# A change to a kernel

A Trainium2 kernel in raw Bass. Each change is traced through the code before it is run; then its result is given, and at the end why.

## The inputs

From the reference program:

~~~python
kernel_name = 'mk_conv_preact_d1_conv_nchw256_r4_664ca6'
_drawn_inputs = setup_inputs
def setup_inputs(seed: int=0):
    np.random.seed(seed)
    _w = jnp.asarray
    def _rec_inputs():
        import jax
        import jax.numpy as jnp
        _gk = jax.random.key(seed)
        x = -0.0003929 + 0.9999 * jax.random.normal(jax.random.fold_in(_gk, 1), (16, 64, 16, 16), jnp.float32)
        return x
    x = _rec_inputs()
    def _L0_conv_setup():
        import jax, jax.numpy as jnp
        import numpy as np
        HEADS = 8
        DIM_HEAD = 16
        DIM = 64
        HIDDEN = HEADS * DIM_HEAD
        EPS = 1e-05
        def group_norm(x, w, b, groups, eps=EPS):
            B, C, H, W = x.shape
            xg = x.reshape(B, groups, C // groups, H, W)
            mu = xg.mean(axis=(2, 3, 4), keepdims=True)
            var = xg.var(axis=(2, 3, 4), keepdims=True)
            xg = (xg - mu) * jax.lax.rsqrt(var + eps)
            x = xg.reshape(B, C, H, W)
            return x * w[None, :, None, None] + b[None, :, None, None]
        key = jax.random.key(seed)
        ks = jax.random.split(key, 4)
        B, H, W = (16, 16, 16)
        x = jax.random.normal(ks[0], (B, DIM, H, W), dtype=jnp.float32)
        qkv_w = jax.random.normal(ks[1], (3 * HIDDEN, DIM), dtype=jnp.float32) * 0.02
        qkv_b = jnp.zeros((3 * HIDDEN,), dtype=jnp.float32)
        out_w = jax.random.normal(ks[2], (DIM, HIDDEN), dtype=jnp.float32) * 0.02
        out_b = jnp.zeros((DIM,), dtype=jnp.float32)
        gn1_w = jnp.ones((DIM,), dtype=jnp.float32)
        gn1_b = jnp.zeros((DIM,), dtype=jnp.float32)
        gn2_w = jnp.ones((DIM,), dtype=jnp.float32)
        gn2_b = jnp.zeros((DIM,), dtype=jnp.float32)
        return {'x': x, 'gn1_w': gn1_w, 'gn1_b': gn1_b, 'qkv_w': qkv_w, 'qkv_b': qkv_b, 'out_w': out_w, 'out_b': out_b, 'gn2_w': gn2_w, 'gn2_b': gn2_b}
    _L0_conv_all = _L0_conv_setup()
    _L0_conv_in = {k: v for k, v in _L0_conv_all.items() if k in ('gn1_w', 'gn1_b', 'qkv_w', 'qkv_b', 'out_w', 'out_b', 'gn2_w', 'gn2_b')}
    del _L0_conv_all
    return {'x': x, 'L0_conv_gn1_w': _L0_conv_in['gn1_w'], 'L0_conv_gn1_b': _L0_conv_in['gn1_b'], 'L0_conv_qkv_w': _L0_conv_in['qkv_w'], 'L0_conv_qkv_b': _L0_conv_in['qkv_b'], 'L0_conv_out_w': _L0_conv_in['out_w'], 'L0_conv_out_b': _L0_conv_in['out_b'], 'L0_conv_gn2_w': _L0_conv_in['gn2_w'], 'L0_conv_gn2_b': _L0_conv_in['gn2_b']}
def setup_inputs(seed=0):
    import zlib
    import numpy as np
    out = dict(_drawn_inputs(seed))
    spreads = {'L0_conv_gn1_w': (1.0, 0.6),
     'L0_conv_gn1_b': (0.0, 0.507),
     'L0_conv_qkv_b': (0.0, 0.1),
     'L0_conv_out_b': (0.0, 0.1),
     'L0_conv_gn2_w': (1.0, 0.2),
     'L0_conv_gn2_b': (0.0, 0.1)}
    factors = {'L0_conv_qkv_w': 3.233}
    for name, (base, spread) in spreads.items():
        noise = np.random.default_rng([zlib.crc32(name.encode()), seed]).standard_normal(out[name].shape)
        drawn = base * np.exp(spread * noise) if base else spread * noise
        out[name] = jnp.asarray(drawn.astype(out[name].dtype))
    for name, factor in factors.items():
        out[name] = (out[name] * factor).astype(out[name].dtype)
    return out
~~~

## The kernel

This version passes the check below. Parts that the changes do not touch are left out, as marked.

~~~python
import numpy as np
import concourse.bass as bass
import concourse.mybir as mybir
from contextlib import ExitStack
F32 = mybir.dt.float32
F32R = mybir.dt.float32r
ALU = mybir.AluOpType
ACT = mybir.ActivationFunctionType
AX = mybir.AxisListType
IMAGES, CHANNELS, SIDE = 16, 64, 16
PIX = SIDE * SIDE
HEADS, DIM = 8, 16
HIDDEN = HEADS * DIM
PAIRS = IMAGES // 2
P = 2 * CHANNELS
CHUNKS = PIX // 128
BLOCKS = 2 * CHUNKS
GROUPS = 32
GROUP_CH = CHANNELS // GROUPS
EPS = 1e-5
QSCALE = DIM ** -0.5
GROUPED = ((0, 1), (1, 3), (3, 5), (5, 8))
GN_STEPS = 6
# ... lines 24 to 31 stand in the diff
        def sb(name, shape, dt=F32):
            return ctx.enter_context(nc.sbuf_tensor(name, shape, dt))
        def sem(name):
            return ctx.enter_context(nc.semaphore(name))
        def bank(name, shape):
            return ctx.enter_context(nc.psum_tensor(name, shape, F32))
        x_sb = sb("x_sb", [P, PAIRS, PIX])
# ... lines 39 to 45 stand in the diff
        bsplit = sb("bsplit", [P, 3 * HIDDEN], F32R)
        ones = sb("ones", [P, 512], F32R)
        scales = sb("scales", [P, 512], F32R)
        xstat = sb("xstat", [P, PAIRS, 6])
        xmv = sb("xmv", [P, PAIRS, 2])
        dev = sb("dev", [P, PAIRS])
        dev2 = sb("dev2", [P, PAIRS])
        gvar = sb("gvar", [P, PAIRS])
        pow_in = sb("pow_in", [P, PAIRS, 2])
        rstd = sb("rstd", [P, PAIRS, 2])
        minus_half = sb("minus_half", [P, 2 * PAIRS])
        coef_a = sb("coef_a", [P, PAIRS])
        mean_a = sb("mean_a", [P, PAIRS])
        coef_b = sb("coef_b", [P, PAIRS])
        coef_p = sb("coef_p", [P, PAIRS])
        mean_r = sb("mean_r", [P, PAIRS])
        rest0 = sb("rest0", [P, PAIRS])
        xn = sb("xn", [P, 2, PIX])
        kmx = sb("kmx", [128, BLOCKS * HEADS])
        ek = sb("ek", [128, 2, BLOCKS * HIDDEN])
        tree = sb("tree", [128, BLOCKS * HEADS, 8])
        tree2 = sb("tree2", [128, BLOCKS * HEADS, 4])
        tree3 = sb("tree3", [128, BLOCKS * HEADS, 2])
        ks = sb("ks", [128, 2, BLOCKS * HEADS])
        rks = sb("rks", [128, BLOCKS * HEADS])
        vs = sb("vs", [128, 2, BLOCKS * HIDDEN])
        nqmax = sb("nqmax", [HIDDEN, 2, 2])
        eq = sb("eq", [HIDDEN, 2, 2, PIX])
# ... lines 74 to 124 stand in the diff
            if value > 0:
                eng.wait_ge(semaphore, value)
        def group_of(p):
            return next(g for g, (a, b) in enumerate(GROUPED) if p < b)
        def of(tensor, p):
            return tensor[:, p:p + 1]
        block = ctx.enter_context(nc.Block())
        @block.sync
        def _(sp):
            x_pair = x.rearrange("(p b) c n -> p (b c) n", b=2)
            o_pair = out.rearrange("(p b) c n -> p (b c) n", b=2)
            for n, (a, b) in enumerate(GROUPED):
                sp.dma_start(x_sb[:, a:b, :], x_pair[a:b].rearrange("p c n -> c p n")).then_inc(x_in[n], DMA)
            for p in range(PAIRS):
                sp.wait_ge(res_ready, p + 1)
                sp.dma_start(o_pair[p], res[:, p, :]).then_inc(stored, DMA)
            sp.wait_ge(stored, DMA * PAIRS)
        @block.gpsimd
        def _(pool):
            nc.gpsimd.memset(brow[:], 0.0).then_inc(b_zero, 1)
            nc.gpsimd.memset(minus_half[:], -0.5)
            nc.gpsimd.memset(ones[:].bitcast(F32), 1.0).then_inc(ones_ready, 1)
            nc.gpsimd.memset(scales[:].bitcast(F32), QSCALE).then_inc(ones_ready, 1)
# ... lines 148 to 154 left out
            def key_sums(p):
# ... lines 156 to 159 left out
                wait(pool, tree_step, 3 * p)
                e = ek[:, r, :].rearrange("p (g d) -> p g d", d=DIM)
                nc.gpsimd.tensor_tensor(tree[:], e[:, :, 0:8], e[:, :, 8:16], ALU.add).then_inc(tree_step, 1)
                pool.wait_ge(tree_step, 3 * p + 1)
                nc.gpsimd.tensor_tensor(tree2[:], tree[:, :, 0:4], tree[:, :, 4:8],
                                        ALU.add).then_inc(tree_step, 1)
                pool.wait_ge(tree_step, 3 * p + 2)
                wait(pool, ksum_ready, p)
                nc.gpsimd.tensor_tensor(tree3[:], tree2[:, :, 0:2], tree2[:, :, 2:4],
                                        ALU.add).then_inc(tree_step, 1)
                pool.wait_ge(tree_step, 3 * p + 3)
                wait(pool, rks_ready, p - 1)
                nc.gpsimd.tensor_tensor(ks[:, r, :], tree3[:, :, 0], tree3[:, :, 1],
                                        ALU.add).then_inc(ksum_ready, 1)
            def gn2_scale(p):
                if not there(p):
# ... lines 176 to 182 stand in the diff
                if not there(p):
                    return
                pool.wait_ge(coef_ready, group_of(p) + 1)
                nc.gpsimd.tensor_scalar(skip[:, p, :], x_sb[:, p, :], of(coef_p, p), of(rest0, p),
                                        ALU.mult, ALU.add).then_inc(skip_ready, 1)
            pool.wait_ge(par_in, DMA)
            group_rstd(0)
            group_rstd(1)
# ... lines 191 to 204 stand in the diff
            act.preload_act_table(ACT.Exp)
            def bias_high():
                act.wait_ge(b_in, DMA)
                nc.scalar.activation(bhigh[:], brow[:], ACT.Copy).then_inc(bhigh_ready, 1)
            def affine(p):
# ... lines 210 to 217 stand in the diff
                if not there(p):
                    return
                r = p % 2
                act.wait_ge(ksub_ready, p + 1)
                nc.scalar.activation(ek[:, r, :], ek[:, r, :], ACT.Exp).then_inc(kexp_ready, 1)
            def query_exp(p):
                if not there(p):
                    return
                r = p % 2
                act.wait_ge(qmax_ready, p + 1)
# ... lines 228 to 234 stand in the diff
            def fold_copy(p):
                if not there(p):
                    return
                r = p % 2
                act.wait_ge(fold_done, p + 1)
# ... lines 240 to 276 stand in the diff
                pe.wait_ge(xmv_ready, g + 1)
# ... lines 278 to 332 stand in the diff
                if not there(p):
# ... lines 334 to 406 stand in the diff
            def raw_stats(g):
                a, b = GROUPED[g]
                dve.wait_ge(x_in[g], DMA)
                for p in range(a, b):
                    nc.vector.bn_stats(xstat[:, p, :], x_sb[:, p, :]).then_inc(xstat_ready, 1)
            def channel_moments(g):
                a, b = GROUPED[g]
                for p in range(a, b):
                    dve.wait_ge(xstat_ready, p + 1)
                    ins = nc.vector.bn_aggr(xmv[:, p, :], xstat[:, p, :])
                ins.then_inc(xmv_ready, 1)
            def averages_of(g):
                a, b = GROUPED[g]
                return gavg_banks[g][:, 0:2 * (b - a)].rearrange("p (a t) -> p a t", t=2)
            def group_variance(g):
                a, b = GROUPED[g]
                avg, s = averages_of(g), GN_STEPS * g
                dve.wait_ge(gavg_done, g + 1)
                nc.vector.tensor_tensor(dev[:, a:b], xmv[:, a:b, 0], avg[:, :, 0],
                                        ALU.subtract).then_inc(gn_step, 1)
                dve.wait_ge(gn_step, s + 1)
                nc.vector.tensor_tensor(dev2[:, a:b], dev[:, a:b], dev[:, a:b], ALU.mult).then_inc(gn_step, 1)
                dve.wait_ge(gn_step, s + 2)
                nc.vector.tensor_tensor(gvar[:, a:b], dev2[:, a:b], avg[:, :, 1], ALU.add).then_inc(gn_step, 1)
                dve.wait_ge(gn_step, s + 3)
                nc.vector.tensor_scalar(pow_in[:, a:b, 0], gvar[:, a:b], EPS, None, ALU.add)
                nc.vector.tensor_scalar(pow_in[:, a:b, 1], gvar[:, a:b], 1.0 + EPS, EPS * EPS,
                                        ALU.mult, ALU.add).then_inc(pow_ready, 1)
            def group_coefficients(g):
                a, b = GROUPED[g]
                avg, s = averages_of(g), GN_STEPS * g
                dve.wait_ge(rstd_ready, g + 1)
                dve.wait_ge(par_in, DMA)
                nc.vector.tensor_scalar(coef_a[:, a:b], rstd[:, a:b, 1], par[:, GN1_W:GN1_W + 1], None,
                                        ALU.mult).then_inc(gn_step, 1)
                nc.vector.tensor_scalar(coef_p[:, a:b], rstd[:, a:b, 0], 1.0, None, ALU.add)
                nc.vector.tensor_tensor(mean_r[:, a:b], rstd[:, a:b, 0], avg[:, :, 0],
                                        ALU.mult).then_inc(gn_step, 1)
                dve.wait_ge(gn_step, s + 5)
                nc.vector.tensor_tensor(mean_a[:, a:b], coef_a[:, a:b], avg[:, :, 0],
                                        ALU.mult).then_inc(gn_step, 1)
                nc.vector.tensor_scalar(rest0[:, a:b], mean_r[:, a:b], -1.0, par[:, GN2_B:GN2_B + 1],
                                        ALU.mult, ALU.add)
                dve.wait_ge(gn_step, s + 6)
                nc.vector.tensor_scalar(coef_b[:, a:b], mean_a[:, a:b], -1.0, par[:, GN1_B:GN1_B + 1],
                                        ALU.mult, ALU.add).then_inc(coef_ready, 1)
# ... lines 453 to 458 stand in the diff
                                               scalar=par[:, LOW_ROW:LOW_ROW + 1], in1=brow[:],
                                               op0=ALU.mult, op1=ALU.add).then_inc(b_ready, 1)
            def spread(t):
                return t.rearrange("p (b g) -> p b g", b=BLOCKS).unsqueeze(3).broadcast_to(
# ... lines 463 to 488 stand in the diff
                    return
                dve.wait_ge(ksum_ready, p + 1)
                wait(dve, vs_ready, p)
                nc.vector.reciprocal(rks[:], ks[:, p % 2, :]).then_inc(rks_ready, 1)
            def last_key_sums():
                p = PAIRS - 1
                dve.wait_ge(kexp_ready, p + 1)
                dve.wait_ge(rks_ready, p - 1)
                nc.vector.tensor_reduce(ks[:, p % 2, :], ek[:, p % 2, :].rearrange("p (g d) -> p g d", d=DIM),
                                        AX.X, ALU.add).then_inc(ksum_ready, 1)
            def scale_values(p):
# ... lines 500 to 509 stand in the diff
                    return
                r = p % 2
                dve.wait_ge(qexp_ready, p + 1)
                wait(dve, fold_ready, p - 1)
# ... lines 514 to 572 stand in the diff
            channel_moments(0)
            group_variance(0)
            prepare_weights()
            raw_stats(1)
            channel_moments(1)
            group_coefficients(0)
            group_variance(1)
            prepare_bias()
            group_coefficients(1)
            raw_stats(2)
            channel_moments(2)
            key_max(0)
            group_variance(2)
            key_shift(0)
            query_max(0)
            group_coefficients(2)
# ... lines 589 to 641 stand in the diff
    from concourse.bass_utils import run_bass_kernel_spmd
    arr = {k: np.ascontiguousarray(v) for k, v in inputs.items()}
    c = np.arange(P)
    names = ("gn1_w", "gn1_b", "out_b", "gn2_w", "gn2_b")
    low_row = np.where(c % 64 < 32, 0.0, -1.0).astype(np.float32)
    params = np.stack([np.concatenate([arr["L0_conv_" + n]] * 2) for n in names] + [low_row], axis=1)
    group = (c[:, None] // GROUP_CH == c[None, :] // GROUP_CH) / GROUP_CH
    image = (c[:, None] // CHANNELS == c[None, :] // CHANNELS) / CHANNELS
    heads = c[:, None] // DIM == c[None, :] // DIM
    matrices = np.stack([np.eye(P) - image, image, heads], axis=1).astype(np.float32)
    data = {
        "x": arr["x"].reshape(IMAGES, CHANNELS, PIX),
        "params": np.concatenate([params, group.astype(np.float32)], axis=1),
        "weights": np.concatenate([np.concatenate([arr["L0_conv_qkv_w"].T] * 2), arr["L0_conv_out_w"].T], axis=1),
        "b_qkv": np.stack([arr["L0_conv_qkv_b"]] * 4),
# ... lines 657 to 661 left out
    out = nc.dram_tensor("out_dram", (IMAGES, CHANNELS, PIX), F32, kind="ExternalOutput").ap()
    attention_kernel(nc, *args, out)
    r = run_bass_kernel_spmd(nc, [{n + "_dram": a for n, a in data.items()}], core_ids=[0])
    return r.results[0]["out_dram"].reshape(IMAGES, CHANNELS, SIDE, SIDE)
~~~

## The check

Each version is built for the chip and then run in the instruction-level simulator with its race detector on. The run must end, and the outputs must be finite and agree with the reference within bounds. A version can fail by a data race, a semaphore race, a deadlock, NaN or inf, wrong values, a read of memory that it has not written, or a refusal by the build. The simulator fills memory that was never written with NaN and refuses most reads of bytes that still belong to an earlier tile. The race detector takes semaphore waits and drains, with what follows from them, as order. Queue order serves between TensorE's matmuls and transposes, except in the row-tile case below; on another engine it does not order a compute instruction's write after an earlier compute instruction's read, whatever the distance. It also counts as data races, when nothing orders them, two engines on one PSUM bank and 32-partition quadrant, reads included; two matmuls from different row tiles of one tiling mode into one bank and quadrant; and two Pool instructions in which different Q7 cores both read or both write the same 16 partitions, the cores being counted from each operand's start partition. A wait on an engine's compute instruction covers its earlier compute instructions. Most reads of SBUF or PSUM bytes last written under another tensor's name are refused, padding included.

## Change 1, to the kernel above

~~~diff
--- before.py
+++ after.py
@@ -24,8 +24,10 @@
 DMA = 16
 GN1_W, GN1_B, OUT_B, GN2_W, GN2_B, LOW_ROW, PARAMS = range(7)
 CENTER, AVG_IMAGE, HEAD_MASK, MATRICES = range(4)
-Q, K, V = (slice(n * HIDDEN, (n + 1) * HIDDEN) for n in range(3))
-WARM = (5, 6, 2, 2, 4, 2)
+Q, KV = slice(0, HIDDEN), slice(HIDDEN, 3 * HIDDEN)
+FOLDS = CHANNELS + 1
+IMAGE_SIZE = CHANNELS * PIX
+WARM = (5, 6, 2, 2, 4)
 def attention_kernel(nc, x, params, weights, b_qkv, matrices, out):
     ctx = ExitStack()
     with ctx:
@@ -39,7 +41,7 @@
         par_avg = sb("par_avg", [P, PARAMS + P])
         par, avg_group = par_avg[:, 0:PARAMS], par_avg[:, PARAMS:PARAMS + P]
         mats = sb("mats", [P, MATRICES, P])
-        w_all = sb("w_all", [P, 3 * HIDDEN + CHANNELS])
+        w_all = sb("w_all", [P, 3 * HIDDEN + FOLDS])
         w_f, wo_sb = w_all[:, 0:3 * HIDDEN], w_all[:, 3 * HIDDEN:]
         brow = sb("brow", [P, 3 * HIDDEN])
         bhigh = sb("bhigh", [P, 3 * HIDDEN], F32R)
@@ -74,51 +76,50 @@
         qs = sb("qs", [HIDDEN, 2, 2])
         rq = sb("rq", [HIDDEN, 2, 2])
         ctxm = sb("ctxm", [HIDDEN, 2, HIDDEN])
-        fold = sb("fold", [HIDDEN, 2, 2, CHANNELS])
-        ostat = sb("ostat", [P, 6])
-        omv = sb("omv", [P, 2, 2])
-        cdev = sb("cdev", [P, 2])
-        msq = sb("msq", [P, 2])
+        fold = sb("fold", [HIDDEN, 2, 2, FOLDS])
+        obc = sb("obc", [P, 1])
+        nb = sb("nb", [P, 2])
+        oc = sb("oc", [P, 2, PIX])
+        osq = sb("osq", [P, PIX])
+        ssq = sb("ssq", [P, 2])
         ve = sb("ve", [P, 2])
         orstd = sb("orstd", [P, 2])
-        obc = sb("obc", [P, 1])
-        tm = sb("tm", [P, 2])
-        tt = sb("tt", [P, 2, PIX])
+        coef_o = sb("coef_o", [P, 2])
         skip = sb("skip", [P, PAIRS, PIX])
         res = sb("res", [P, PAIRS, PIX])
-        k_ps = [bank(f"k_ps{u}", [128, BLOCKS, HEADS, DIM]) for u in range(2)]
-        v_ps = [bank(f"v_ps{u}", [128, BLOCKS, HEADS, DIM]) for u in range(2)]
-        q_ps = bank("q_ps", [128, 2, PIX])
-        c_ps = bank("c_ps", [128, 512])
+        kv_ps = [bank(f"kv_ps{u}", [128, 2, CHUNKS, 2, HEADS, DIM]) for u in range(2)]
+        q_ps = bank("q_ps", [128, 2, 2, PIX])
         o_ps = [bank(f"o_ps{u}", [128, 512]) for u in range(2)]
         MEAN, VAR = PIX, PIX + 1
-        ctx_ps = c_ps[:, 0:2 * HIDDEN]
-        fold_ps = c_ps[:, 2 * HIDDEN:2 * HIDDEN + 2 * CHANNELS]
         gavg_banks = (o_ps[0], o_ps[1]) * 2
         x_in = [sem(f"x_in{n}") for n in range(len(GROUPED))]
         par_in, mats_in, w_in, b_in = (sem(n) for n in ("par_in", "mats_in", "w_in", "b_in"))
         b_zero, ones_ready = sem("b_zero"), sem("ones_ready")
         w_ready, bhigh_ready, b_ready = sem("w_ready"), sem("bhigh_ready"), sem("b_ready")
+        wsum_step, wsum_ready = sem("wsum_step"), sem("wsum_ready")
         obc_done, obc_ready = sem("obc_done"), sem("obc_ready")
         xstat_ready, xmv_ready, gavg_done = sem("xstat_ready"), sem("xmv_ready"), sem("gavg_done")
         gn_step, pow_ready, rstd_ready = sem("gn_step"), sem("pow_ready"), sem("rstd_ready")
         coef_ready, xn_ready = sem("coef_ready"), sem("xn_ready")
-        k0_done, v1_done, q1_done = sem("k0_done"), sem("v1_done"), sem("q1_done")
-        k_done, v_done, q_done = sem("k_done"), sem("v_done"), sem("q_done")
+        kv_done = [sem(f"kv_done{n}") for n in range(2)]
+        q_done = [sem(f"q_done{n}") for n in range(2)]
         kmax_ready, ksub_ready, kexp_ready = sem("kmax_ready"), sem("ksub_ready"), sem("kexp_ready")
         tree_step = sem("tree_step")
         ksum_ready, rks_ready, vs_ready = sem("ksum_ready"), sem("rks_ready"), sem("vs_ready")
         qmax_ready, qexp_ready, rq_ready = sem("qmax_ready"), sem("qexp_ready"), sem("rq_ready")
         ctx_done, ctxm_ready, fold_done, fold_ready = (
             sem("ctx_done"), sem("ctxm_ready"), sem("fold_done"), sem("fold_ready"))
-        out_done, ostat_ready, omv_ready = sem("out_done"), sem("ostat_ready"), sem("omv_ready")
-        cen_done, cdev_ready, msq_ready = sem("cen_done"), sem("cdev_ready"), sem("msq_ready")
-        var_done, ve_ready, gn2_ready = sem("var_done"), sem("ve_ready"), sem("gn2_ready")
-        tm_ready, tt_ready = sem("tm_ready"), sem("tt_ready")
+        mean_done, out_done, nb_ready = sem("mean_done"), sem("out_done"), sem("nb_ready")
+        ssq_ready, oc_ready, var_done = sem("ssq_ready"), sem("oc_ready"), sem("var_done")
+        ve_ready, gn2_ready, coef_o_ready = sem("ve_ready"), sem("gn2_ready"), sem("coef_o_ready")
         skip_ready, res_ready = sem("skip_ready"), sem("res_ready")
         stored = sem("stored")
         def rows(image):
             return slice(image * CHANNELS, (image + 1) * CHANNELS)
+        def folded(image):
+            return slice(image * FOLDS, (image + 1) * FOLDS)
+        def context_of(r):
+            return o_ps[r][:, PIX:PIX + 2 * HIDDEN].rearrange("p (i d) -> p i d", i=2)
         def there(p):
             return 0 <= p < PAIRS
         def wait(eng, semaphore, value):
@@ -176,7 +177,7 @@
                     return
                 r = p % 2
                 pool.wait_ge(ve_ready, p + 1)
-                wait(pool, res_ready, p - 1)
+                wait(pool, coef_o_ready, p - 1)
                 nc.gpsimd.tensor_tensor(orstd[:, r:r + 1], ve[:, r:r + 1], minus_half[:, 0:1],
                                         ALU.pow).then_inc(gn2_ready, 1)
             def residual(p):
@@ -191,14 +192,18 @@
             group_rstd(2)
             key_sums(0)
             group_rstd(3)
-            for i in range(1, PAIRS + 3):
+            for i in range(1, PAIRS):
                 gn2_scale(i - 3)
+                residual(i - 1)
                 key_sums(i)
-                residual(i - 1)
+            gn2_scale(PAIRS - 3)
+            residual(PAIRS - 1)
+            gn2_scale(PAIRS - 2)
+            gn2_scale(PAIRS - 1)
         @block.scalar
         def _(act):
             act.dma_start(par_avg[:], params).then_inc(par_in, DMA)
-            act.dma_start(w_all[:], weights).then_inc(w_in, DMA)
+            act.dma_start(w_all[:, 0:3 * HIDDEN + CHANNELS], weights).then_inc(w_in, DMA)
             act.wait_ge(b_zero, 1)
             act.dma_start(brow[0:97:32, :], b_qkv).then_inc(b_in, DMA)
             act.dma_start(mats[:], matrices).then_inc(mats_in, DMA)
@@ -210,8 +215,9 @@
                 if not there(p):
                     return
                 act.wait_ge(coef_ready, group_of(p) + 1)
-                wait(act, k_done, p - 1)
-                wait(act, q_done, p - 1)
+                for image in range(2):
+                    wait(act, kv_done[image], p - 1)
+                    wait(act, q_done[image], p - 1)
                 nc.scalar.activation(xn[:, p % 2, :], x_sb[:, p, :], ACT.Identity, bias=of(coef_b, p),
                                      scale=of(coef_a, p)).then_inc(xn_ready, 1)
             def key_exp(p):
@@ -228,7 +234,7 @@
                 wait(act, out_done, p - 1)
                 wait(act, rq_ready, p - 1)
                 for image in range(2):
-                    last = nc.scalar.activation(eq[:, r, image, :], q_ps[:, image, :], ACT.Exp,
+                    last = nc.scalar.activation(eq[:, r, image, :], q_ps[:, image, 0, :], ACT.Exp,
                                                 bias=nqmax[:, r, image:image + 1],
                                                 accum_out=qs[:, r, image:image + 1])
                 last.then_inc(qexp_ready, 1)
@@ -240,37 +246,48 @@
                 act.wait_ge(rq_ready, p + 1)
                 wait(act, out_done, p - 1)
                 for image in range(2):
-                    last = nc.scalar.activation(fold[:, r, image, :],
-                                                fold_ps[:, image * CHANNELS:(image + 1) * CHANNELS],
+                    last = nc.scalar.activation(fold[:, r, image, :], o_ps[r][:, folded(image)],
                                                 ACT.Copy, scale=rq[:, r, image:image + 1])
                 last.then_inc(fold_ready, 1)
-            def shift_output(p):
-                if not there(p):
-                    return
-                r = p % 2
-                act.wait_ge(ve_ready, p + 1)
-                act.wait_ge(tm_ready, p + 1)
+            def squares(p):
+                if not there(p):
+                    return
+                r = p % 2
+                act.wait_ge(out_done, p + 1)
+                act.wait_ge(nb_ready, p + 1)
+                wait(act, var_done, p - 1)
+                nc.scalar.activation(osq[:], o_ps[r][:, 0:PIX], ACT.Square, bias=of(nb, r),
+                                     accum_out=of(ssq, r)).then_inc(ssq_ready, 1)
+            def centred(p):
+                if not there(p):
+                    return
+                r = p % 2
                 wait(act, res_ready, p - 1)
-                nc.scalar.activation(tt[:, r, :], o_ps[r][:, 0:PIX], ACT.Identity, bias=tm[:, r:r + 1],
-                                     scale=par[:, GN2_W:GN2_W + 1]).then_inc(tt_ready, 1)
+                nc.scalar.activation(oc[:, r, :], o_ps[r][:, 0:PIX], ACT.Identity,
+                                     bias=of(nb, r)).then_inc(oc_ready, 1)
             affine(0)
             bias_high()
             affine(1)
-            for i in range(0, PAIRS):
-                shift_output(i - 3)
+            key_exp(0)
+            query_exp(0)
+            for i in range(1, PAIRS):
+                fold_copy(i - 2)
+                affine(i + 1)
+                squares(i - 2)
+                centred(i - 2)
                 key_exp(i)
-                affine(i + 2)
                 query_exp(i)
-                fold_copy(i - 1)
+            fold_copy(PAIRS - 2)
+            squares(PAIRS - 2)
+            centred(PAIRS - 2)
             fold_copy(PAIRS - 1)
-            shift_output(PAIRS - 3)
-            shift_output(PAIRS - 2)
-            shift_output(PAIRS - 1)
+            squares(PAIRS - 1)
+            centred(PAIRS - 1)
         @block.tensor
         def _(pe):
-            def warm_up(count):
+            def warm_up(count, to):
                 for n in range(count):
-                    nc.tensor.matmul(c_ps[:], ones[:, 0:128], ones[:], start=True, stop=True,
+                    nc.tensor.matmul(to, ones[:, 0:128], ones[:], start=True, stop=True,
                                      skip_group_check=True)
             def group_average(g):
                 a, b = GROUPED[g]
@@ -278,55 +295,46 @@
                 wait(pe, coef_ready, g - 1)
                 nc.tensor.matmul(gavg_banks[g][:, 0:2 * (b - a)], avg_group,
                                  xmv[:, a:b, :], start=True, stop=True).then_inc(gavg_done, 1)
-            def bias(to, image, columns):
-                nc.tensor.matmul(to[:], ones[rows(image), 0:128],
-                                 bsplit[rows(image), columns].unsqueeze(1).broadcast_to(
-                                     [CHANNELS, BLOCKS, HIDDEN]),
-                                 start=True, stop=False, skip_group_check=True)
-            def pixels_by(to, p, image, columns, last):
-                r = p % 2
+            def keys_values(p):
+                if not there(p):
+                    return
+                r = p % 2
+                pe.wait_ge(xn_ready, p + 1)
+                wait(pe, vs_ready, p - 1)
+                for image in range(2):
+                    nc.tensor.matmul(kv_ps[r][:, image, :, :, :, :], ones[rows(image), 0:128],
+                                     bsplit[rows(image), KV].unsqueeze(1).broadcast_to(
+                                         [CHANNELS, CHUNKS, 2 * HIDDEN]),
+                                     start=True, stop=False, skip_group_check=True)
                 for chunk in range(CHUNKS):
-                    ins = nc.tensor.matmul(to[:, image * CHUNKS + chunk, :, :],
-                                           xn[rows(image), r, chunk * 128:(chunk + 1) * 128],
-                                           w_f[rows(image), columns], start=False,
-                                           stop=(last and chunk == CHUNKS - 1), skip_group_check=True)
-                return ins
-            def queries_of(p, image, last):
-                return nc.tensor.matmul(q_ps[:, image, :], w_f[rows(image), Q], xn[rows(image), p % 2, :],
-                                        start=False, stop=last, skip_group_check=True)
-            def keys_values_queries(p):
-                if not there(p):
-                    return
-                r = p % 2
-                pe.wait_ge(xn_ready, p + 1)
-                wait(pe, ksub_ready, p - 1)
-                bias(k_ps[r], 0, K)
-                wait(pe, vs_ready, p - 1)
-                bias(v_ps[r], 1, V)
-                pixels_by(k_ps[r], p, 0, K, False).then_inc(k0_done, 1)
-                pixels_by(v_ps[r], p, 1, V, False).then_inc(v1_done, 1)
+                    for image in range(2):
+                        ins = nc.tensor.matmul(kv_ps[r][:, image, chunk, :, :, :],
+                                               xn[rows(image), r, chunk * 128:(chunk + 1) * 128],
+                                               w_f[rows(image), KV], start=False, stop=(chunk == CHUNKS - 1),
+                                               skip_group_check=True)
+                        if chunk == CHUNKS - 1:
+                            ins.then_inc(kv_done[image], 1)
+            def queries(p):
+                if not there(p):
+                    return
+                r = p % 2
                 wait(pe, qexp_ready, p)
-                nc.tensor.matmul(q_ps[:, :, :], bsplit[rows(1), Q],
-                                 scales[rows(1), :].rearrange("p (i n) -> p i n", i=2), start=True, stop=False,
-                                 skip_group_check=True)
-                queries_of(p, 1, False).then_inc(q1_done, 1)
-                pe.wait_ge(v1_done, p + 1)
-                pixels_by(v_ps[r], p, 0, V, True).then_inc(v_done, 1)
-                pe.wait_ge(k0_done, p + 1)
-                pixels_by(k_ps[r], p, 1, K, True).then_inc(k_done, 1)
-                pe.wait_ge(q1_done, p + 1)
-                queries_of(p, 0, True).then_inc(q_done, 1)
+                for image in range(2):
+                    nc.tensor.matmul(q_ps[:, image, 0, :], bsplit[rows(image), Q], scales[rows(image), 0:PIX],
+                                     start=True, stop=False, skip_group_check=True)
+                for image in range(2):
+                    nc.tensor.matmul(q_ps[:, image, 0, :], w_f[rows(image), Q], xn[rows(image), r, :],
+                                     start=False, stop=True, skip_group_check=True).then_inc(q_done[image], 1)
             def context(p):
                 if not there(p):
                     return
                 r = p % 2
                 pe.wait_ge(vs_ready, p + 1)
-                wait(pe, fold_ready, p)
+                wait(pe, oc_ready, p - 1)
                 for blk in range(BLOCKS):
                     image, chunk = divmod(blk, CHUNKS)
                     cols = slice(blk * HIDDEN, (blk + 1) * HIDDEN)
-                    ins = nc.tensor.matmul(ctx_ps[:, image * HIDDEN:(image + 1) * HIDDEN],
-                                           vs[:, r, cols], ek[:, r, cols],
+                    ins = nc.tensor.matmul(context_of(r)[:, image, :], vs[:, r, cols], ek[:, r, cols],
                                            start=(blk == 0), stop=(chunk == CHUNKS - 1), skip_group_check=True)
                 ins.then_inc(ctx_done, 1)
             def folds(p):
@@ -334,73 +342,77 @@
                     return
                 pe.wait_ge(ctxm_ready, p + 1)
                 for image in range(2):
-                    ins = nc.tensor.matmul(fold_ps[:, image * CHANNELS:(image + 1) * CHANNELS],
-                                           ctxm[:, image, :], wo_sb[:], start=False, stop=True,
+                    ins = nc.tensor.matmul(o_ps[p % 2][:, folded(image)], ctxm[:, image, :], wo_sb,
+                                           start=(image == 0), stop=True, skip_group_check=True)
+                ins.then_inc(fold_done, 1)
+            def means(p):
+                if not there(p):
+                    return
+                r = p % 2
+                pe.wait_ge(fold_ready, p + 1)
+                for image in range(2):
+                    ins = nc.tensor.matmul(o_ps[r][rows(image), MEAN:MEAN + 1],
+                                           qs[:, r, image:image + 1].broadcast_to([HIDDEN, CHANNELS]),
+                                           fold[:, r, image, CHANNELS:FOLDS], start=True, stop=True,
                                            skip_group_check=True)
-                ins.then_inc(fold_done, 1)
+                ins.then_inc(mean_done, 1)
             def outputs(p):
                 if not there(p):
                     return
                 r = p % 2
                 pe.wait_ge(fold_ready, p + 1)
                 pe.wait_ge(qexp_ready, p + 1)
-                wait(pe, tt_ready, p - 1)
-                for image in range(2):
-                    ins = nc.tensor.matmul(o_ps[r][rows(image), 0:PIX],
-                                           fold[:, r, image, :], eq[:, r, image, :], start=True, stop=True)
+                for image in range(2):
+                    ins = nc.tensor.matmul(o_ps[r][rows(image), 0:PIX], fold[:, r, image, 0:CHANNELS],
+                                           eq[:, r, image, :], start=True, stop=True, skip_group_check=True)
                 ins.then_inc(out_done, 1)
-            def centre(p):
-                if not there(p):
-                    return
-                r = p % 2
-                pe.wait_ge(omv_ready, p + 1)
-                nc.tensor.matmul(o_ps[r][:, MEAN:MEAN + 1], mats[:, CENTER, :], omv[:, r, 0:1],
-                                 start=True, stop=True).then_inc(cen_done, 1)
             def variance(p):
                 if not there(p):
                     return
                 r = p % 2
-                pe.wait_ge(msq_ready, p + 1)
-                nc.tensor.matmul(o_ps[r][:, VAR:VAR + 1], mats[:, AVG_IMAGE, :], msq[:, r:r + 1],
-                                 start=True, stop=True).then_inc(var_done, 1)
+                pe.wait_ge(ssq_ready, p + 1)
+                pe.wait_ge(oc_ready, p + 1)
+                nc.tensor.matmul(o_ps[r][:, VAR:VAR + 1], mats[:, AVG_IMAGE, :], of(ssq, r),
+                                 start=True, stop=True, skip_group_check=True).then_inc(var_done, 1)
+            early = kv_ps[1][:, 0, :, :, :, :]
             pe.wait_ge(ones_ready, 2)
-            warm_up(WARM[0])
+            warm_up(WARM[0], early)
             pe.wait_ge(par_in, DMA)
             group_average(0)
-            warm_up(WARM[1])
+            warm_up(WARM[1], early)
             group_average(1)
             pe.wait_ge(w_ready, 1)
             pe.wait_ge(b_ready, 1)
-            keys_values_queries(0)
+            keys_values(0)
+            queries(0)
             group_average(2)
-            warm_up(WARM[2])
-            keys_values_queries(1)
+            warm_up(WARM[2], early)
+            keys_values(1)
             group_average(3)
             pe.wait_ge(mats_in, DMA)
             pe.wait_ge(coef_ready, 3)
             nc.tensor.matmul(o_ps[0][:, 0:1], mats[:, CENTER, :], par[:, OUT_B:OUT_B + 1],
                              start=True, stop=True).then_inc(obc_done, 1)
-            warm_up(WARM[4])
-            context(0)
-            keys_values_queries(2)
-            folds(0)
+            queries(1)
+            pe.wait_ge(obc_ready, 1)
+            warm_up(WARM[4], o_ps[0][:])
             pe.wait_ge(coef_ready, len(GROUPED))
-            pe.wait_ge(obc_ready, 1)
-            for i in range(2, PAIRS):
-                variance(i - 3)
+            pe.wait_ge(wsum_ready, 1)
+            for i in range(1, PAIRS):
+                means(i - 2)
                 outputs(i - 2)
                 context(i - 1)
-                keys_values_queries(i + 1)
+                variance(i - 2)
+                keys_values(i + 1)
                 folds(i - 1)
-                centre(i - 2)
+                queries(i + 1)
+            means(PAIRS - 2)
             outputs(PAIRS - 2)
             context(PAIRS - 1)
-            centre(PAIRS - 2)
+            variance(PAIRS - 2)
             folds(PAIRS - 1)
-            variance(PAIRS - 3)
-            variance(PAIRS - 2)
+            means(PAIRS - 1)
             outputs(PAIRS - 1)
-            centre(PAIRS - 1)
             variance(PAIRS - 1)
         @block.vector
         def _(dve):
@@ -453,6 +465,13 @@
             def prepare_weights():
                 dve.wait_ge(w_in, DMA)
                 nc.vector.tensor_scalar(w_f[:, Q], w_f[:, Q], QSCALE, None, ALU.mult).then_inc(w_ready, 1)
+            def sum_output_weights():
+                nc.vector.tensor_reduce(wo_sb[:, CHANNELS:FOLDS], wo_sb[:, 0:CHANNELS], AX.X,
+                                        ALU.add).then_inc(wsum_step, 1)
+            def mean_output_weights():
+                dve.wait_ge(wsum_step, 1)
+                nc.vector.tensor_scalar(wo_sb[:, CHANNELS:FOLDS], wo_sb[:, CHANNELS:FOLDS], 1.0 / IMAGE_SIZE,
+                                        None, ALU.mult).then_inc(wsum_ready, 1)
             def prepare_bias():
                 dve.wait_ge(bhigh_ready, 1)
                 nc.vector.scalar_tensor_tensor(out=bsplit[:], in0=bhigh[:].bitcast(F32),
@@ -463,26 +482,30 @@
                     [128, BLOCKS, HEADS, DIM])
             def per_head(t):
                 return t.rearrange("p (b g d) -> p b g d", b=BLOCKS, g=HEADS)
+            def half_of(p, n):
+                return kv_ps[p % 2][:].rearrange("p i c t g d -> p (i c) t g d")[:, :, n, :, :]
             def key_max(p):
                 if not there(p):
                     return
-                dve.wait_ge(k_done, p + 1)
+                for image in range(2):
+                    dve.wait_ge(kv_done[image], p + 1)
                 wait(dve, ksub_ready, p)
-                nc.vector.tensor_reduce(kmx[:], k_ps[p % 2][:], AX.X, ALU.max).then_inc(kmax_ready, 1)
+                nc.vector.tensor_reduce(kmx[:], half_of(p, 0), AX.X, ALU.max).then_inc(kmax_ready, 1)
             def key_shift(p):
                 if not there(p):
                     return
                 r = p % 2
                 dve.wait_ge(kmax_ready, p + 1)
                 wait(dve, ctx_done, p - 1)
-                nc.vector.tensor_tensor(per_head(ek[:, r, :]), k_ps[r][:], spread(kmx[:]),
+                nc.vector.tensor_tensor(per_head(ek[:, r, :]), half_of(p, 0), spread(kmx[:]),
                                         ALU.subtract).then_inc(ksub_ready, 1)
             def query_max(p):
                 if not there(p):
                     return
-                dve.wait_ge(q_done, p + 1)
+                for image in range(2):
+                    dve.wait_ge(q_done[image], p + 1)
                 wait(dve, qexp_ready, p - 1)
-                nc.vector.tensor_reduce(nqmax[:, p % 2, :], q_ps[:, :, :], AX.X, ALU.max,
+                nc.vector.tensor_reduce(nqmax[:, p % 2, :], q_ps[:, :, 0, :], AX.X, ALU.max,
                                         negate=True).then_inc(qmax_ready, 1)
             def key_norm(p):
                 if not there(p):
@@ -500,10 +523,9 @@
                 if not there(p):
                     return
                 r = p % 2
-                dve.wait_ge(v_done, p + 1)
                 dve.wait_ge(rks_ready, p + 1)
                 wait(dve, ctx_done, p - 1)
-                nc.vector.tensor_tensor(per_head(vs[:, r, :]), v_ps[r][:], spread(rks[:]),
+                nc.vector.tensor_tensor(per_head(vs[:, r, :]), half_of(p, 1), spread(rks[:]),
                                         ALU.mult).then_inc(vs_ready, 1)
             def mask_context(p):
                 if not there(p):
@@ -514,59 +536,44 @@
                 nc.vector.reciprocal(rq[:, r, :], qs[:, r, :]).then_inc(rq_ready, 1)
                 dve.wait_ge(ctx_done, p + 1)
                 wait(dve, fold_done, p)
-                nc.vector.tensor_tensor(ctxm[:], ctx_ps.rearrange("p (i d) -> p i d", i=2),
+                nc.vector.tensor_tensor(ctxm[:], context_of(r),
                                         mats[:, HEAD_MASK, :].unsqueeze(1).broadcast_to([P, 2, HIDDEN]),
                                         ALU.mult).then_inc(ctxm_ready, 1)
-            def output_stats(p):
-                if not there(p):
-                    return
-                dve.wait_ge(out_done, p + 1)
-                wait(dve, omv_ready, p)
-                nc.vector.bn_stats(ostat[:], o_ps[p % 2][:, 0:PIX]).then_inc(ostat_ready, 1)
-            def output_moments(p):
-                if not there(p):
-                    return
-                dve.wait_ge(ostat_ready, p + 1)
-                wait(dve, msq_ready, p - 1)
-                wait(dve, cen_done, p - 1)
-                nc.vector.bn_aggr(omv[:, p % 2, :], ostat[:]).then_inc(omv_ready, 1)
-            def deviation(p):
+            def output_bias():
+                dve.wait_ge(obc_done, 1)
+                nc.vector.tensor_copy(obc[:], o_ps[0][:, 0:1]).then_inc(obc_ready, 1)
+            def minus_mean(p):
                 if not there(p):
                     return
                 r = p % 2
                 wait(dve, obc_ready, 1)
-                dve.wait_ge(cen_done, p + 1)
-                nc.vector.tensor_tensor(cdev[:, r:r + 1], o_ps[r][:, MEAN:MEAN + 1], obc[:],
-                                        ALU.add).then_inc(cdev_ready, 1)
-            def squared_deviation(p):
-                if not there(p):
-                    return
-                r = p % 2
-                dve.wait_ge(cdev_ready, p + 1)
-                wait(dve, var_done, p - 1)
-                nc.vector.scalar_tensor_tensor(out=msq[:, r:r + 1], in0=cdev[:, r:r + 1],
-                                               scalar=cdev[:, r:r + 1], in1=omv[:, r, 1:2],
-                                               op0=ALU.mult, op1=ALU.add).then_inc(msq_ready, 1)
-                wait(dve, tt_ready, p - 1)
-                nc.vector.scalar_tensor_tensor(out=tm[:, r:r + 1], in0=cdev[:, r:r + 1],
-                                               scalar=omv[:, r, 0:1], in1=par[:, GN2_W:GN2_W + 1],
-                                               op0=ALU.subtract, op1=ALU.mult).then_inc(tm_ready, 1)
+                dve.wait_ge(mean_done, p + 1)
+                wait(dve, oc_ready, p - 1)
+                nc.vector.tensor_tensor(of(nb, r), obc[:], o_ps[r][:, MEAN:MEAN + 1],
+                                        ALU.subtract).then_inc(nb_ready, 1)
             def variance_eps(p):
                 if not there(p):
                     return
                 r = p % 2
                 dve.wait_ge(var_done, p + 1)
                 wait(dve, gn2_ready, p - 1)
-                nc.vector.tensor_scalar(ve[:, r:r + 1], o_ps[r][:, VAR:VAR + 1], EPS, None,
+                nc.vector.tensor_scalar(of(ve, r), o_ps[r][:, VAR:VAR + 1], 1.0 / PIX, EPS, ALU.mult,
                                         ALU.add).then_inc(ve_ready, 1)
+            def output_scale(p):
+                if not there(p):
+                    return
+                r = p % 2
+                dve.wait_ge(gn2_ready, p + 1)
+                nc.vector.tensor_scalar(of(coef_o, r), of(orstd, r), par[:, GN2_W:GN2_W + 1], None,
+                                        ALU.mult).then_inc(coef_o_ready, 1)
             def finish(p):
                 if not there(p):
                     return
                 r = p % 2
-                dve.wait_ge(tt_ready, p + 1)
+                dve.wait_ge(coef_o_ready, p + 1)
+                dve.wait_ge(oc_ready, p + 1)
                 dve.wait_ge(skip_ready, p + 1)
-                dve.wait_ge(gn2_ready, p + 1)
-                nc.vector.scalar_tensor_tensor(out=res[:, p, :], in0=tt[:, r, :], scalar=orstd[:, r:r + 1],
+                nc.vector.scalar_tensor_tensor(out=res[:, p, :], in0=oc[:, r, :], scalar=of(coef_o, r),
                                                in1=skip[:, p, :], op0=ALU.mult,
                                                op1=ALU.add).then_inc(res_ready, 1)
             raw_stats(0)
@@ -589,53 +596,50 @@
             raw_stats(3)
             channel_moments(3)
             key_max(1)
+            output_bias()
             key_norm(0)
             group_variance(3)
             scale_values(0)
             key_shift(1)
             query_max(1)
-            dve.wait_ge(obc_done, 1)
-            nc.vector.tensor_copy(obc[:], o_ps[0][:, 0:1]).then_inc(obc_ready, 1)
+            sum_output_weights()
+            group_coefficients(3)
+            mean_output_weights()
             mask_context(0)
-            group_coefficients(3)
-            for i in range(2, PAIRS):
+            for i in range(2, PAIRS - 1):
                 key_max(i)
-                deviation(i - 3)
                 key_norm(i - 1)
-                squared_deviation(i - 3)
+                minus_mean(i - 2)
                 scale_values(i - 1)
-                variance_eps(i - 3)
                 key_shift(i)
                 query_max(i)
-                if i == PAIRS - 1:
-                    mask_context(i - 1)
-                    last_key_sums()
-                    output_stats(i - 2)
-                    output_moments(i - 2)
-                    break
-                output_stats(i - 2)
+                variance_eps(i - 2)
+                output_scale(i - 3)
                 mask_context(i - 1)
                 finish(i - 3)
-                output_moments(i - 2)
+            key_max(PAIRS - 1)
+            key_norm(PAIRS - 2)
+            minus_mean(PAIRS - 3)
+            scale_values(PAIRS - 2)
+            key_shift(PAIRS - 1)
+            query_max(PAIRS - 1)
+            variance_eps(PAIRS - 3)
+            mask_context(PAIRS - 2)
+            last_key_sums()
+            output_scale(PAIRS - 4)
             key_norm(PAIRS - 1)
             scale_values(PAIRS - 1)
-            output_stats(PAIRS - 2)
-            output_moments(PAIRS - 2)
+            minus_mean(PAIRS - 2)
             finish(PAIRS - 4)
+            output_scale(PAIRS - 3)
             mask_context(PAIRS - 1)
-            deviation(PAIRS - 3)
-            squared_deviation(PAIRS - 3)
-            deviation(PAIRS - 2)
-            squared_deviation(PAIRS - 2)
-            variance_eps(PAIRS - 3)
+            finish(PAIRS - 3)
             variance_eps(PAIRS - 2)
-            finish(PAIRS - 3)
-            output_stats(PAIRS - 1)
-            output_moments(PAIRS - 1)
+            minus_mean(PAIRS - 1)
+            output_scale(PAIRS - 2)
             finish(PAIRS - 2)
-            deviation(PAIRS - 1)
-            squared_deviation(PAIRS - 1)
             variance_eps(PAIRS - 1)
+            output_scale(PAIRS - 1)
             finish(PAIRS - 1)
 def kernel(**inputs):
     import concourse.bacc as bacc
~~~

### Trace

1. Hunks in order.
- Slices: `Q`, `KV`, `FOLDS`=65, a shorter `WARM`.
- `w_all`/`wo_sb` gain one column.
- Buffers: `nb`, `oc`, `osq`, `ssq`, `coef_o` are new; `fold` widens. PSUM becomes `kv_ps` ×2, `q_ps` and `o_ps` ×2; `c_ps` goes.
- Semaphores: `kv_done[2]`, `q_done[2]`, `mean_done`, `nb_ready`, `ssq_ready`, `oc_ready`, `coef_o_ready`, `wsum_*`. `context_of` puts the context in columns 256:512 of `o_ps[r]`.
- Pool: a new loop order, and a `coef_o_ready` wait.
- Scalar: `squares` and `centred` replace `shift_output`; the loop is reordered.
- Tensor: `keys_values`, `queries` and `means` are new; context, folds and outputs all target `o_ps`.
- Vector: weight sums, `half_of`, `minus_mean`, `output_scale`; new schedule.

2. PSUM space. `kv_ps[u]` is 2·2·2·8·16 = 1024 fp32, or two banks; two of them take 4. `q_ps` is 1024 fp32, 2 banks. `o_ps` takes 2. The total is 8, exactly all banks.

3. Do row tiles now share a bank? In `keys_values`, `rows(0)` writes `kv_ps[r][:, 0]` (512 fp32, the first bank) and `rows(1)` writes `[:, 1]` (the second). `q_ps[:, image, 0, :]` starts at fp32 0 or 512, again one bank per image. One row tile per bank, so the removed `k0_done`/`v1_done` waits are not needed.

4. Accumulation flags in `o_ps[r]`. Context: blk 0 starts and clears the bank, blk 1 adds, blk 2 lands on clear bits and overwrites, blk 3 adds. No other PE write falls among those four. Folds: image 0 starts (columns 0:65), image 1 (65:130) overwrites. Each `means`, `outputs` and `variance` matmul is complete in itself. Values are sound.

5. The new weight column. The DMA fills `w_all[:, 0:448]`; column 448 is written by `sum_output_weights` after `prepare_weights` has waited on `w_in`. `mean_output_weights` waits `wsum_step` 1, and PE waits `wsum_ready` 1 before the first `folds`. Written before read.

6. Algebra. `means` gives Σ_h qs·fold_sum/16384, which is the image mean, since `qs` is the pixel sum of `eq`. `nb = obc - mean`, where `obc` is out_b less its average. `centred` adds `nb`; `squares` accumulates per channel; `AVG_IMAGE` averages over 64 channels and `variance_eps` multiplies by 1/256. This matches group norm over 64·256 values.

7. Does `context(p)` overrun readers of `o_ps[r]` from pair p-2? It has `wait(pe, oc_ready, p - 1)`, covering `centred(p-2)` and the earlier ACT `squares(p-2)`. The DVE reader `variance_eps(p-2)` runs in DVE trip i=p, while `scale_values(p)`, whose `vs_ready` p+1 the context awaits, runs in trip i=p+1. For p=2: `variance_eps(0)` in trip 2, `scale_values(2)` in trip 3. Ordered.

8. Start-up use of `o_ps`. Group averages sit in both banks; `pe.wait_ge(coef_ready, len(GROUPED))` comes before any context. The warm-up into `o_ps[0]` follows `pe.wait_ge(obc_ready, 1)`, after the DVE copy of column 0. Covered.

9. Inside one pair, bank `o_ps[r]`, following p=0. PE context(0) → `ctx_done` → DVE `mask_context` → `ctxm_ready` → PE folds → `fold_done` → ACT `fold_copy` → `fold_ready` → PE `means(0)`, which increments `mean_done` to 1. All ordered so far.

10. Then what separates `means(0)`'s DVE reader from `outputs(0)`? The reader is `minus_mean`: `dve.wait_ge(mean_done, p + 1)`, then `tensor_tensor(of(nb, r), obc[:], o_ps[r][:, MEAN:MEAN + 1], ...)`. PE trip i=2 runs `means(0)`, then `outputs(0)`, whose waits are `fold_ready` ≥ 1 and `qexp_ready` ≥ 1. Both already hold: `means` waited on the same `fold_ready`, and `fold_copy(0)` ran on ACT after `query_exp(0)`. So `outputs(0)` writes `o_ps[0][rows, 0:256]` straight behind `means(0)`, while DVE may read column 256 of that bank in all four quadrants.

11. Could the read be ordered before the write some other way? `outputs` has no wait on `nb_ready`; the only `nb_ready` wait is ACT's in `squares`, which also follows `out_done`. `fold_ready` 1 stems from `rq_ready` 1 and `fold_done` 1, both upstream of `mean_done`. No.

12. Could the write be ordered before the read? `minus_mean(0)` waits `obc_ready` 1 and `mean_done` 1. Ahead of it on DVE in trip 2 are `key_max(2)`, needing `keys_values(2)`, which PE issued in trip 1, and `key_norm(1)`, needing Pool `key_sums(1)`, fed by `key_exp(1)` in ACT trip 1. None needs `out_done` 1. A wait on `mean_done` covers only earlier PE instructions, and outputs come later. Unordered both ways.

13. Do disjoint columns excuse it? By the Trainium skill's PSUM page, a TensorE write against a VectorE read on one bank × quadrant collides even at disjoint columns, each bank being 512 fp32; columns 0:255 and 256 share it. The check counts such a pair as a data race.

14. The middle trip i=4 has the same pair: `means(2)`, `outputs(2)` against `minus_mean(2)`. At the end, `means(7)` and `outputs(7)` run back to back too, with `minus_mean(7)` waiting only `obc_ready` 1, `mean_done` 8 and `oc_ready` 6.

15. Deadlock, trip i=2. DVE `minus_mean(0)` needs only `means(0)`; `scale_values(1)` then feeds `context(1)`; ACT squares(0) and centred(0) feed `variance(0)`, then `variance_eps(0)`; `mask_context(1)` feeds `folds(1)`; `queries(3)` awaits `query_exp(2)`, fed by `queries(2)` of trip 1. Pool trip 3's `gn2_scale(0)` needs `ve_ready` 1 from DVE trip 2. No cycle.

16. Other reuse. `oc` rewriting waits `res_ready`; `nb` rewriting waits `oc_ready`; `ssq` waits `var_done`. `coef_o` is rewritten only after gn2, reached through `centred(p)`'s `res_ready` wait, so after `finish(p-2)`. `xn` waits both `kv_done` and `q_done`. No further fault.

17. Weighing: the kernel builds, does not hang, and its arithmetic is right. The one fault is the missing order between DVE `minus_mean(p)` and PE `outputs(p)` on bank `o_ps[r]`, present from pair 0. The forecast is a data race, a PSUM bank conflict.

Verdict before the run: it fails with a data race (chance of passing: 4 in 100).

### Result

The version failed with a data race.

~~~text
PsumBankConflict: PSUM bank conflict (core 0): DVE READ(o_ps0) and the earlier PE WRITE(o_ps0) both use PSUM bank 6, partitions 0-31, and nothing orders them: the earlier instruction is PE instruction #61 and engine DVE is only synchronized with PE instructions through #60.
Prior Instruction I-471 :  PE Matmult wait:S[qexp_ready]>=1 out=[dt.float32@o_ps0_set:[[512, 64], [1, 256]]] in=[dt.float32@eq_set:[[1024, 128], [1, 256]], dt.float32@fold_set:[[260, 128], [1, 64]]] start_tensor_calc=True stop_tensor_calc=True tile_size=(128, 64) tile_position=(0, 0) 
Current Instruction I-822 : DVE TensorTensor wait:S[mean_done]>=1 out=[dt.float32@nb_set:[[2, 128], [1, 1]]] in=[dt.float32@obc_set:[[1, 128], [1, 1]], dt.float32@o_ps0_set+256:[[512, 128], [1, 1]]] op=AluOpType.subtract  update:S[nb_ready]++1
~~~

## Trying a fix

Step 10 found it: PE #61 is the image-0 `outputs(0)` matmul, and DVE I-822 is `minus_mean(0)`, whose `mean_done` wait covers PE only through #60. Both use bank 6. `outputs` must wait for this pair's `nb_ready`; that one line covers every pair.

~~~diff
--- before.py
+++ after.py
@@ -363,4 +363,5 @@
                 pe.wait_ge(fold_ready, p + 1)
                 pe.wait_ge(qexp_ready, p + 1)
+                pe.wait_ge(nb_ready, p + 1)
                 for image in range(2):
                     ins = nc.tensor.matmul(o_ps[r][rows(image), 0:PIX], fold[:, r, image, 0:CHANNELS],
~~~

The read of `MEAN` now completes before `outputs(p)` writes its bank. The risk is a deadlock. In trip i, `minus_mean(i-2)` follows `key_max(i)` and `key_norm(i-1)`, fed by PE and ACT trips before i. The tail's `minus_mean(6)` and `minus_mean(7)` need only `means` and earlier work, never their own `outputs`. The bank's later users follow `oc_ready` or `var_done`. A fault hidden behind this early stop remains possible, but none is visible in the printed lines. Chance of passing: 90 in 100.

The patched version passed the check.

The run confirms that the added `nb_ready` wait orders the pair without a deadlock, and no second conflict was hidden; the patched version was not run on a chip. This cures the fault. It gives up the overlap of `outputs(p)` with the DVE subtract. A wait on `out_done` in `minus_mean` could order the pair too. The forecast's "later users follow `oc_ready` or `var_done`" misses `squares(p)`, which waits for `out_done` and `nb_ready`, and `centred(p)`, which comes behind it on ACT.

## Why change 1 failed

The deciding rule is in the check's text and the Trainium skill's PSUM page: two engines conflict by bank × 32-partition quadrant, not by address, so accesses by two engines to one bank and quadrant need an order even at disjoint columns.

Before the change, the first reader after `outputs` was `output_stats`, which waited for `out_done`. The next PE write to the bank, `centre`, waited for `omv_ready`, which lies behind that read. The change put a small result in front of `outputs`, with a DVE reader of its own, and gave neither side such a wait.

On a chip, the skill page says overlapping accesses of this kind raise `PSUM_COLLISION` and mostly return wrong data to the reader; not run.

The trace in hindsight. The verdict before the run was right. Steps 10 to 13 decided it, and they hold. The patched version settles the doubts of steps 3, 4, 6, 7, 8 and 16 as far as the simulator reaches, since the lines they rest on stand in it unchanged. The order of calls that step 15 traced is also unchanged, and it ends even with one more PE wait. The repeats in step 14 (pairs 2 and 7) were not shown failing separately, as the check stopped at the first conflict; with the wait in place they pass.

To carry over. When a small PSUM result gets its own early semaphore, check what TensorE issues next into the same bank and quadrant: the reader must either wait for that write too or hold it back, whatever the columns.
